# A change to a kernel

A Trainium2 kernel in raw Bass. Each change is traced through the code before it is run; then its result is given, and at the end why.

## The inputs

From the reference program:

~~~python
kernel_name = 'mk_seq_preln_d1_jaxref_r4_826e3a'
_drawn_inputs = setup_inputs
def setup_inputs(seed: int=0):
    np.random.seed(seed)
    _w = jnp.asarray
    def _L0_attn_setup():
        import jax, jax.numpy as jnp
        import numpy as np
        import math
        B, N, E, D = (4, 2048, 256, 64)
        key = jax.random.key(seed)
        kx, kq, kk, kv, ko = jax.random.split(key, 5)
        x = jax.random.normal(kx, (B, N, E), dtype=jnp.float32)
        wq = jnp.sign(jax.random.normal(kq, (D, E), dtype=jnp.float32)) / math.sqrt(E)
        wk = jnp.sign(jax.random.normal(kk, (D, E), dtype=jnp.float32)) / math.sqrt(E)
        wv = jnp.sign(jax.random.normal(kv, (D, E), dtype=jnp.float32)) / math.sqrt(E)
        wo = jnp.sign(jax.random.normal(ko, (E, D), dtype=jnp.float32)) / math.sqrt(D)
        return {'x': x, 'wq': wq, 'wk': wk, 'wv': wv, 'wo': wo}
    _L0_attn_in = _L0_attn_setup()
    def _L0_ffn_setup():
        import jax, jax.numpy as jnp
        import numpy as np
        import math
        BETA = 0.9
        THRESHOLD = 1.0
        NUM_STEPS = 5
        ALPHA = 2.0
        @jax.custom_vjp
        def spike_fn(u):
            return (u > 0).astype(u.dtype)
        def _spike_fwd(u):
            return (spike_fn(u), u)
        def _spike_bwd(u, g):
            s = jnp.pi / 2.0 * ALPHA * u
            return (g * (ALPHA / 2.0) / (1.0 + s * s),)
        spike_fn.defvjp(_spike_fwd, _spike_bwd)
        key = jax.random.key(seed)
        k1, k2, k3 = jax.random.split(key, 3)
        n_embd = 256
        x = jax.random.normal(k1, (4, 512, n_embd), dtype=jnp.float32)
        W_fc = jax.random.normal(k2, (4 * n_embd, n_embd), dtype=jnp.float32) / math.sqrt(n_embd)
        W_proj = jax.random.normal(k3, (n_embd, 4 * n_embd), dtype=jnp.float32) / math.sqrt(4 * n_embd)
        return {'x': x, 'W_fc': W_fc, 'W_proj': W_proj}
    _L0_ffn_in = _L0_ffn_setup()
    _d = {'L0_attn_x': _L0_attn_in['x'], 'L0_attn_wq': _L0_attn_in['wq'], 'L0_attn_wk': _L0_attn_in['wk'], 'L0_attn_wv': _L0_attn_in['wv'], 'L0_attn_wo': _L0_attn_in['wo'], 'L0_ffn_W_fc': _L0_ffn_in['W_fc'], 'L0_ffn_W_proj': _L0_ffn_in['W_proj']}
    _x0 = _d['L0_attn_x']
    _d['L0_attn_x'] = jax.random.normal(jax.random.fold_in(jax.random.key(seed), 1), (8, 1024, 256), dtype=_x0.dtype)
    del _x0
    return _d
def setup_inputs(seed=0):
    import zlib
    import numpy as np
    out = dict(_drawn_inputs(seed))
    spreads = {}
    factors = {}
    for name, (base, spread) in spreads.items():
        noise = np.random.default_rng([zlib.crc32(name.encode()), seed]).standard_normal(out[name].shape)
        drawn = base * np.exp(spread * noise) if base else spread * noise
        out[name] = jnp.asarray(drawn.astype(out[name].dtype))
    for name, factor in factors.items():
        out[name] = (out[name] * factor).astype(out[name].dtype)
    return out
~~~

## The kernel

This version passes the check below. Parts that the changes do not touch are left out, as marked.

~~~python
import concourse.bass as bass
from concourse import mybir
from contextlib import ExitStack
import math
import numpy as np
BATCHES, SEQ, EMB, HEAD, HID = 8, 1024, 256, 64, 1024
P = 128
GROUP = 512
TILES = GROUP // P
GROUPS = BATCHES * SEQ // GROUP
PER_BATCH = SEQ // GROUP
EC = EMB // P
FC = HID // P
GE = TILES * EMB
RING = 4
EPS = 1e-5
ATT_SCALE = math.sqrt(3.0 / HEAD)
BETA, THRESHOLD, NUM_STEPS = 0.9, 1.0, 5
UNROLL = 4
FIRST = 1
LOOPS = (GROUPS - 3 - FIRST) // UNROLL
LAST = FIRST + UNROLL * LOOPS
def spike_counts(y):
    y, one = np.float32(y), np.float32(1.0)
    mem, count = np.float32(0.0), 0
# ... lines 26 to 33 left out
        low, high = (int(np.float32(v).view(np.int32)) for v in (0.01, 4.0))
# ... lines 35 to 42 left out
def build(nc, x, w_kv, w_qq, w_o, w_up, w_down, out):
    f32, f32r = mybir.dt.float32, mybir.dt.float32r
    ACT, ALU = mybir.ActivationFunctionType, mybir.AluOpType
    THETA = spike_thresholds()
    x_d = x.rearrange("(g p t) e -> g p (t e)", p=P, t=TILES)
    out_d = out.rearrange("(g p t) e -> g p (t e)", p=P, t=TILES)
    with ExitStack() as ctx:
        def sb(name, shape, dt=f32):
            return ctx.enter_context(nc.sbuf_tensor(name, shape, dt))
        def bank(name):
            return ctx.enter_context(nc.psum_tensor(name, [P, 512], f32))
        def sem(name):
            return ctx.enter_context(nc.semaphore(name))
# ... lines 56 to 60 left out
        wup_h, wup_l = (sb(f"wup_{s}", [P, EC, HID], f32r) for s in "hl")
        wdn_h, wdn_l = (sb(f"wdn_{s}", [P, FC, EMB], f32r) for s in "hl")
        ident = sb("ident", [P, P])
        xs = sb("xs", [P, RING, GE])
        x1 = sb("x1", [P, RING, GE])
        xn = sb("xn", [P, GE])
        x2n = sb("x2n", [P, GE])
        xnT_h, xnT_l = (sb(f"xnT_{s}", [P, 2, EC, GROUP], f32r) for s in "hl")
        x2T_h, x2T_l = (sb(f"x2T_{s}", [P, 2, EC, GROUP], f32r) for s in "hl")
        qT = sb("qT", [P, 2, GROUP], f32r)
# ... lines 71 to 76 left out
        hid = sb("hid", [P, 4, GROUP])
        hid_h, hid_l = (sb(f"hid_{s}", [P, 2, FC, GROUP], f32r) for s in "hl")
        wup_raw = hid[:, :, :].rearrange("p s n -> p (s n)")
        wdn_raw = x1[:, 2:4, :].rearrange("p s n -> p (s n)")
# ... lines 81 to 84 left out
        ve = [sb(f"ve{n}", [P, TILES]) for n in (1, 2)]
        rstd = [sb(f"rstd{n}", [P, TILES]) for n in (1, 2)]
        neg_half = sb("neg_half", [P, TILES])
        hid_ps = [bank(f"hid_ps{n}") for n in range(2)]
        y_ps = [bank(f"y_ps{n}") for n in range(2)]
        work_ps = [bank(f"work_ps{n}") for n in range(2)]
        kv_ps = bank("kv_ps")
        e_ps = bank("e_ps")
        def turn_banks(r, n):
            return {1: hid_ps, 2: hid_ps}.get(n, work_ps) if isinstance(r, int) else work_ps
        def turn2_banks(r, n):
            return {0: y_ps}.get(n, work_ps) if isinstance(r, int) else work_ps
        def q_bank(r, n):
            return {0: work_ps[1]}.get(n, work_ps[0]) if isinstance(r, int) else work_ps[0]
# ... lines 99 to 103 left out
        x1_free = [sem(f"x1_free{n}") for n in range(RING)]
        w_loaded = {n: sem(f"w_loaded_{n}") for n in ("kv", "qq", "o", "up", "down")}
        ident_zero, ident_ready, half_ready = sem("ident_zero"), sem("ident_ready"), sem("half_ready")
        wkv_high, wkv_ready = sem("wkv_high"), sem("wkv_ready")
        wqq_high, wqq_ready = sem("wqq_high"), sem("wqq_ready")
        wup_high, wup_ready = sem("wup_high"), sem("wup_ready")
        wdn_high, wdn_ready = sem("wdn_high"), sem("wdn_ready")
        stats_done = [sem(f"stats{n}_done") for n in (1, 2)]
        moments_ready = [sem(f"moments{n}_ready") for n in (1, 2)]
        aggregated = [sem(f"moments{n}_aggregated") for n in (1, 2)]
        rstd_ready = [sem(f"rstd{n}_ready") for n in (1, 2)]
        norm_ready = [sem("xn_ready"), sem("x2n_ready")]
        norm_turned = [sem("xn_turned"), sem("x2n_turned")]
        xnT_high, xnT_ready = sem("xnT_high"), sem("xnT_ready")
        x2T_high, x2T_ready = sem("x2T_high"), sem("x2T_ready")
        kvT_done, kvT_ready = sem("kvT_done"), sem("kvT_ready")
# ... lines 120 to 123 left out
        att_done, x1_ready = sem("att_done"), sem("x1_ready")
        up_done, relu_done, hid_done = sem("up_done"), sem("relu_done"), sem("hid_done")
        hid_high, hid_ready = sem("hid_high"), sem("hid_ready")
        y_done, count_step, out_ready = sem("y_done"), sem("count_step"), sem("out_ready")
        last_y_done, last_step = sem("last_y_done"), sem("last_step")
# ... lines 129 to 132 left out
        def upto(r, n, per=1, plus=0):
            return counted(r, per * n + plus, per * UNROLL)
        def upto_batches(r, n):
            return counted(r, n // PER_BATCH, UNROLL // PER_BATCH)
        def upto_slot(r, n):
            return counted(r, 16 * (n // RING + 1), 16 * UNROLL // RING)
        def steps(eng, step):
            for i in range(0, FIRST):
                step(0, i)
            with eng.Fori(0, LOOPS) as r:
                for j in range(UNROLL):
                    step(r, FIRST + j)
            for i in range(LAST, GROUPS + 1):
                step(0, i)
        def there(r, n):
            return not isinstance(r, int) or 0 <= n < GROUPS
        def is_first(r, i):
            return isinstance(r, int) and i == 0
        def is_last(r, n):
            return isinstance(r, int) and n == GROUPS - 1
        def lane(r, n, which):
            return 1 if isinstance(r, int) and n == 1 else which
        def closes_batch(n):
            return n % PER_BATCH == PER_BATCH - 1
        block = ctx.enter_context(nc.Block())
        @block.sync
        def _(sp):
            def load(r, n):
                if there(r, n - RING):
                    sp.wait_ge(x1_ready, upto(r, n - RING + 1))
                sp.dma_start(xs[:, n % RING, :], x_d[r * UNROLL + n, :, :]).then_inc(x_loaded[n % RING], 16)
            def store(r, n):
                sp.wait_ge(out_ready, upto(r, n + 1, 2))
                sp.dma_start(out_d[r * UNROLL + n, :, :], x1[:, n % RING, :]).then_inc(x1_free[n % RING], 16)
            def store_last(first, end):
                sp.wait_ge(last_step, end * (NUM_STEPS + 1))
                n, cols = GROUPS - 1, slice(first * EMB, end * EMB)
                sp.dma_start(out_d[n, :, cols], x1[:, n % RING, cols]).then_inc(x1_free[n % RING], 16)
            def step(r, i):
                if there(r, i + RING + 1):
                    load(r, i + RING + 1)
                if there(r, i - 1):
                    store(r, i - 1)
            for pair, loaded in enumerate((first_pair_loaded, x_loaded[0])):
                cols = slice(pair * GE // 2, (pair + 1) * GE // 2)
                sp.dma_start(xs[:, 0, cols], x_d[0, :, cols]).then_inc(loaded, 16)
            sp.dma_start(wkv_raw[:, :], w_kv).then_inc(w_loaded["kv"], 16)
            load(0, 1)
            sp.dma_start(wqq_raw[:, :], w_qq).then_inc(w_loaded["qq"], 16)
            sp.dma_start(wo2[:, :], w_o).then_inc(w_loaded["o"], 16)
            load(0, 2)
            sp.dma_start(wup_raw, w_up).then_inc(w_loaded["up"], 16)
            sp.dma_start(wdn_raw, w_down).then_inc(w_loaded["down"], 16)
            load(0, 3)
            for i in range(-1, FIRST):
                step(0, i)
            loops = (GROUPS - RING - 1 - FIRST) // UNROLL
            with sp.Fori(0, loops) as r:
                for j in range(UNROLL):
                    step(r, FIRST + j)
            for i in range(FIRST + UNROLL * loops, GROUPS):
                step(0, i)
            store_last(0, 2)
            store_last(2, 3)
            store_last(3, 4)
            for n, s in enumerate(x1_free):
                sp.wait_ge(s, 16 * (GROUPS // RING + 1 + 2 * (n == (GROUPS - 1) % RING)))
        @block.gpsimd
        def _(pool):
            nc.gpsimd.memset(ident[:, :], 0.0).then_inc(ident_zero, 1)
            nc.gpsimd.memset(neg_half[:, :], -0.5).then_inc(half_ready, 1)
            pool.wait_ge(ident_zero, 1)
            nc.gpsimd.affine_select(out=ident[:, :], in_=ident[:, :], compare_op=ALU.not_equal, fill=1.0, base=0,
                                    pattern=[[-1, P]], channel_multiplier=1).then_inc(ident_ready, 1)
            pool.wait_ge(half_ready, 1)
            def inverse_deviation(r, n, which):
                pool.wait_ge(moments_ready[which], upto(r, n + 1))
                b = lane(r, n, which)
                nc.gpsimd.tensor_tensor(rstd[b][:, :], ve[b][:, :], neg_half[:, :], ALU.pow)\
                    .then_inc(rstd_ready[which], 1)
            def low_half_of_weights(out_high, raw, high, low, ready, h):
                pool.wait_ge(out_high, h + 1)
                chunks = slice(h * high.shape[1] // 2, (h + 1) * high.shape[1] // 2)
                nc.gpsimd.tensor_tensor(low[:, chunks, :], raw.rearrange("p (k n) -> p k n", k=low.shape[1])[:, chunks, :],
                                        high[:, chunks, :].bitcast(f32), ALU.subtract).then_inc(ready, 1)
            def low_half(r, i, c):
                pool.wait_ge(hid_high, upto(r, i, FC, c + 1))
                nc.gpsimd.tensor_tensor(hid_l[:, i % 2, c, :], hid[:, c % 4, :], hid_h[:, i % 2, c, :].bitcast(f32),
                                        ALU.subtract).then_inc(hid_ready, 1)
            def step(r, i):
                for c in range(FC):
                    if c == 1 and there(r, i + 3) and not is_first(r, i):
                        inverse_deviation(r, i + 3, 0)
                    if c == 4 and there(r, i + 1):
                        inverse_deviation(r, i + 1, 1)
                    if there(r, i):
                        low_half(r, i, c)
            inverse_deviation(0, 0, 0)
            inverse_deviation(0, 1, 0)
            inverse_deviation(0, 2, 0)
            low_half_of_weights(wup_high, wup_raw, wup_h, wup_l, wup_ready, 0)
            low_half_of_weights(wup_high, wup_raw, wup_h, wup_l, wup_ready, 1)
            low_half_of_weights(wdn_high, wdn_raw, wdn_h, wdn_l, wdn_ready, 0)
            inverse_deviation(0, 0, 1)
            low_half_of_weights(wdn_high, wdn_raw, wdn_h, wdn_l, wdn_ready, 1)
            inverse_deviation(0, 3, 0)
            steps(pool, step)
        @block.scalar
        def _(act):
            def high_half_of_weights(loaded, raw, high, out_high):
                act.wait_ge(loaded, 16)
                nc.scalar.activation(high[:, :, :], raw, ACT.Copy).then_inc(out_high, 1)
            def half_of_columns(loaded, raw, high, out_high, h):
                act.wait_ge(loaded, 16)
                chunks = slice(h * high.shape[1] // 2, (h + 1) * high.shape[1] // 2)
                nc.scalar.activation(high[:, chunks, :], raw.rearrange("p (k n) -> p k n", k=high.shape[1])[:, chunks, :],
                                     ACT.Copy).then_inc(out_high, 1)
            def rectify(r, i, c):
                act.wait_ge(up_done, upto(r, i, FC, c + 1))
# ... lines 252 to 262 left out
            def kvT_out(r, n):
                act.wait_ge(kvT_done, upto(r, n + 1))
                if there(r, n - 1):
                    act.wait_ge(kv_turned, upto(r, n))
                nc.scalar.activation(kvT[:, :], kv_bank(r, n)[:, :], ACT.Copy).then_inc(kvT_ready, 1)
            def kv_high_half(r, n):
                act.wait_ge(kv_turned, upto(r, n + 1))
                if there(r, n - 1):
                    act.wait_ge(energy_done, upto(r, n))
                src = kv_bank(r, n)[:, :].rearrange("p (a d) -> p a d", d=HEAD)
                dst = kv[:, :, :, 0, :].rearrange("p t s d -> p (t s) d")
                nc.scalar.activation(dst, src, ACT.Copy).then_inc(kv_high, 1)
            def q_high_half(r, n):
                act.wait_ge(q_done, upto(r, n + 1))
                if there(r, n - 2):
                    act.wait_ge(att_done, upto(r, n - 1))
                nc.scalar.activation(qT[:, n % 2, :], q_bank(r, n)[:, :], ACT.Copy).then_inc(q_high, 1)
            def energy_first_half(r, n):
                act.wait_ge(energy_done, upto(r, n + 1))
                if there(r, n - PER_BATCH):
                    act.wait_ge(energy_ready, upto_batches(r, n - 1))
                nc.scalar.activation(energy_half[:, :], e_ps[:, 0:HEAD], ACT.Copy, scale=ATT_SCALE)\
                    .then_inc(energy_out, 1)
            def eo_high_half(r, n):
                act.wait_ge(eo_done, upto_batches(r, n + 1))
                if there(r, n - 2):
                    act.wait_ge(att_done, upto(r, n - 1))
                nc.scalar.activation(eo_h[:, :], e_ps[:, 0:EMB], ACT.Copy).then_inc(eo_high, 1)
            def xnT_high_half(r, n):
                act.wait_ge(norm_turned[0], upto(r, n + 1))
                if there(r, n - 2):
                    act.wait_ge(q_done, upto(r, n - 1))
                    act.wait_ge(kvT_done, upto(r, n - 1))
                for k in range(EC):
                    nc.scalar.activation(xnT_h[:, n % 2, k, :], turn_banks(r, n)[k][:, :], ACT.Copy).then_inc(xnT_high, 1)
            def x2T_high_half(r, n):
                act.wait_ge(norm_turned[1], upto(r, n + 1))
                if there(r, n - 2):
                    act.wait_ge(up_done, upto(r, n - 1, FC))
                for k in range(EC):
                    nc.scalar.activation(x2T_h[:, n % 2, k, :], turn2_banks(r, n)[k][:, :], ACT.Copy).then_inc(x2T_high, 1)
# ... lines 304 to 328 left out
            high_half_of_weights(w_loaded["qq"], wqq_raw[:, :], wqq_h, wqq_high)
            xnT_high_half(0, 0)
            xnT_high_half(0, 1)
            half_of_columns(w_loaded["up"], wup_raw, wup_h, wup_high, 0)
            kvT_out(0, 0)
            kv_high_half(0, 0)
            kvT_out(0, 1)
            q_high_half(0, 0)
            kv_high_half(0, 1)
            half_of_columns(w_loaded["up"], wup_raw, wup_h, wup_high, 1)
            energy_first_half(0, PER_BATCH - 1)
            q_high_half(0, 1)
            eo_high_half(0, PER_BATCH - 1)
            xnT_high_half(0, 2)
            half_of_columns(w_loaded["down"], wdn_raw, wdn_h, wdn_high, 0)
            kvT_out(0, 2)
            q_high_half(0, 2)
            kv_high_half(0, 2)
            half_of_columns(w_loaded["down"], wdn_raw, wdn_h, wdn_high, 1)
            x2T_high_half(0, 0)
            steps(act, step)
        @block.vector
        def _(dve):
            def as_f32(half):
                return half.bitcast(f32)
# ... lines 354 to 356 left out
            def low_half_of_weights(out_high, raw, high, low, ready):
                dve.wait_ge(out_high, 1)
                nc.vector.tensor_tensor(low[:, :, :], raw.rearrange("p (k n) -> p k n", k=low.shape[1]),
                                        as_f32(high[:, :, :]), ALU.subtract).then_inc(ready, 1)
            def kv_low_half(r, n):
                dve.wait_ge(kv_high, upto(r, n + 1))
                src = kv_bank(r, n)[:, :].rearrange("p (a d) -> p a d", d=HEAD)
                high = kv[:, :, :, 0, :].rearrange("p t s d -> p (t s) d")
                low = kv[:, :, :, 1, :].rearrange("p t s d -> p (t s) d")
                nc.vector.tensor_tensor(low, src, as_f32(high), ALU.subtract).then_inc(kv_ready, 1)
            def moments(r, n, which):
                b = lane(r, n, which)
                if there(r, n - 1) and b == which:
                    dve.wait_ge(norm_ready[which], upto(r, n, 2))
                if isinstance(r, int) and which == 1 and n == 0:
                    dve.wait_ge(norm_ready[0], 4)
                for t in range(TILES):
                    if t == TILES // 2 and isinstance(r, int) and n == 0 and which == 0:
                        dve.wait_ge(x_loaded[0], 16)
                    last = nc.vector.bn_stats(stat[b][:, t, :], (xs, x1)[which][:, n % RING, t * EMB:(t + 1) * EMB])
                last.then_inc(stats_done[which], 1)
                dve.wait_ge(stats_done[which], upto(r, n + 1))
                nc.vector.memset(credit[:, 1 + RING + which:2 + RING + which], 0.0)
                for t in range(TILES):
                    last = nc.vector.bn_aggr(mv[b][:, t, :], stat[b][:, t, :])
                last.then_inc(aggregated[which], 1)
                dve.wait_ge(aggregated[which], upto(r, n + 1))
                nc.vector.tensor_scalar(ve[b][:, :], mv[b][:, :, 1], EPS, None, ALU.add)\
                    .then_inc(moments_ready[which], 1)
            def normalise(r, n, which):
                b = lane(r, n, which)
                dve.wait_ge(rstd_ready[which], upto(r, n + 1))
                if there(r, n - 1) and b == which:
                    dve.wait_ge(norm_turned[which], upto(r, n))
                if isinstance(r, int) and which == 1 and n == 0:
                    dve.wait_ge(norm_turned[0], 2)
                for t in range(TILES):
                    cols = slice(t * EMB, (t + 1) * EMB)
                    last = nc.vector.tensor_scalar((xn, x2n)[b][:, cols], (xs, x1)[which][:, n % RING, cols],
                                                   mv[b][:, t, 0:1], rstd[b][:, t:t + 1],
                                                   ALU.subtract, ALU.mult)
                    if t % 2:
                        last.then_inc(norm_ready[which], 1)
            def residual(r, n):
                dve.wait_ge(att_done, upto(r, n + 1))
                dve.wait_ge(x1_free[n % RING], upto_slot(r, n))
                for k in range(2):
                    cols = slice(k * 512, (k + 1) * 512)
                    last = nc.vector.tensor_tensor(x1[:, n % RING, cols], work_ps[k][:, :], xs[:, n % RING, cols],
                                                   ALU.add)
                last.then_inc(x1_ready, 1)
                dve.wait_ge(x1_ready, upto(r, n + 1))
            def xnT_low_half(r, n):
                for k in range(EC):
                    dve.wait_ge(xnT_high, upto(r, n, EC, k + 1))
                    last = nc.vector.tensor_tensor(xnT_l[:, n % 2, k, :], turn_banks(r, n)[k][:, :],
                                                   as_f32(xnT_h[:, n % 2, k, :]), ALU.subtract)
                last.then_inc(xnT_ready, 1)
            def x2T_low_half(r, n):
                for k in range(EC):
                    dve.wait_ge(x2T_high, upto(r, n, EC, k + 1))
                    last = nc.vector.tensor_tensor(x2T_l[:, n % 2, k, :], turn2_banks(r, n)[k][:, :],
                                                   as_f32(x2T_h[:, n % 2, k, :]), ALU.subtract)
                last.then_inc(x2T_ready, 1)
            def q_low_half(r, n):
                dve.wait_ge(q_high, upto(r, n + 1))
                nc.vector.tensor_tensor(qT[HEAD:P, n % 2, :], q_bank(r, n)[HEAD:P, :],
                                        as_f32(qT[HEAD:P, n % 2, :]), ALU.subtract).then_inc(q_ready, 1)
            def energy_sum(r, n):
                dve.wait_ge(energy_out, upto_batches(r, n + 1))
                if there(r, n - PER_BATCH):
                    dve.wait_ge(eo_done, upto_batches(r, n - 1))
                for twice in range(2):
                    last = nc.vector.scalar_tensor_tensor(energy[:, twice, :], e_ps[:, HEAD:P], ATT_SCALE,
                                                          energy_half[:, :], ALU.mult, ALU.add)
                last.then_inc(energy_ready, 1)
            def eo_low_half(r, n):
                dve.wait_ge(eo_high, upto_batches(r, n + 1))
                nc.vector.tensor_tensor(eo_l[:, :], e_ps[:, 0:EMB], as_f32(eo_h[:, :]), ALU.subtract)\
                    .then_inc(eo_ready, 1)
            PAIR_OPS = 2 * (NUM_STEPS + 1)
            COUNTED = PAIR_OPS - 2
            def spikes(r, n, pair, ops):
                for o in ops:
                    level, a = o // 2, o % 2
                    y = y_ps[pair][:, a * EMB:(a + 1) * EMB]
                    acc = cnt[:, pair, a, :]
                    cols = slice((2 * pair + a) * EMB, (2 * pair + a + 1) * EMB)
                    if o == 0:
                        dve.wait_ge(y_done, upto(r, n, 2, pair + 1))
                        if pair:
                            dve.wait_ge(out_ready, upto(r, n, 2, 1))
                    if 2 <= o < PAIR_OPS - 1:
                        dve.wait_ge(count_step, upto(r, n, 2 * COUNTED, pair * COUNTED + o - 1))
                    if o == PAIR_OPS - 1:
                        dve.wait_ge(y_free, upto(r, n, 2, pair + 3))
                    if level == 0:
                        nc.vector.tensor_scalar(acc, y, THETA[0], None, ALU.is_gt).then_inc(count_step, 1)
                    elif level < NUM_STEPS:
                        nc.vector.scalar_tensor_tensor(acc, y, THETA[level], acc, ALU.is_gt, ALU.add)\
                            .then_inc(y_free if o == PAIR_OPS - 3 else count_step, 1)
                    else:
                        nc.vector.scalar_tensor_tensor(x1[:, n % RING, cols], acc, 1.0 / NUM_STEPS,
                                                       x1[:, n % RING, cols], ALU.mult, ALU.add)\
                            .then_inc(out_ready if o == PAIR_OPS - 1 else count_step, 1)
            def last_spikes(t):
                cols = slice(t * EMB, (t + 1) * EMB)
                acc, mine = cnt[:, t // 2, t % 2, :], x1[:, (GROUPS - 1) % RING, cols]
                y = last_banks[t][:, 0:EMB]
                dve.wait_ge(last_y_done, t + 1)
                dve.wait_ge(out_ready, 2 * (GROUPS - 1))
                nc.vector.tensor_scalar(acc, y, THETA[0], None, ALU.is_gt).then_inc(last_step, 1)
                for level in range(1, NUM_STEPS):
                    dve.wait_ge(last_step, t * (NUM_STEPS + 1) + level)
                    nc.vector.scalar_tensor_tensor(acc, y, THETA[level], acc, ALU.is_gt, ALU.add)\
                        .then_inc(last_step, 1)
                dve.wait_ge(last_step, t * (NUM_STEPS + 1) + NUM_STEPS)
                nc.vector.scalar_tensor_tensor(mine, acc, 1.0 / NUM_STEPS, mine, ALU.mult, ALU.add)\
                    .then_inc(last_step, 1)
            def first_moments(r, n):
                if isinstance(r, int) and n == 0:
                    dve.wait_ge(first_pair_loaded, 16)
                else:
                    dve.wait_ge(x_loaded[n % RING], upto_slot(r, n))
                moments(r, n, 0)
            def step(r, i):
# ... lines 483 to 486 left out
                if there(r, i + 2) and closes_batch(i + 2):
                    energy_sum(r, i + 2)
                if there(r, i + 3) and not is_first(r, i):
                    normalise(r, i + 3, 0)
                if there(r, i + 2) and closes_batch(i + 2):
                    eo_low_half(r, i + 2)
                if there(r, i + 1):
# ... lines 494 to 501 left out
                if there(r, i - 1):
                    spikes(r, i - 1, 0, range(0, PAIR_OPS // 2))
                if there(r, i + 1):
                    normalise(r, i + 1, 1)
                if there(r, i - 1):
                    spikes(r, i - 1, 0, range(PAIR_OPS // 2, PAIR_OPS))
                if there(r, i + 1):
# ... lines 509 to 513 left out
            first_moments(0, 0)
            low_half_of_weights(wkv_high, wkv_raw[:, :], wkv_h, wkv_l, wkv_ready)
            first_moments(0, 1)
            normalise(0, 0, 0)
            normalise(0, 1, 0)
            xnT_low_half(0, 0)
            xnT_low_half(0, 1)
            low_half_of_weights(wqq_high, wqq_raw[:, :], wqq_h, wqq_l, wqq_ready)
            first_moments(0, 2)
            kv_low_half(0, 0)
            normalise(0, 2, 0)
            kv_low_half(0, 1)
            q_low_half(0, 0)
            energy_sum(0, PER_BATCH - 1)
            q_low_half(0, 1)
            eo_low_half(0, PER_BATCH - 1)
            xnT_low_half(0, 2)
            residual(0, 0)
            moments(0, 0, 1)
            q_low_half(0, 2)
            normalise(0, 0, 1)
            kv_low_half(0, 2)
            x2T_low_half(0, 0)
            first_moments(0, 3)
            normalise(0, 3, 0)
            steps(dve, step)
        @block.tensor
        def _(pe):
# ... lines 542 to 547 left out
            def keep_warm(rounds, idle=y_ps[1]):
                with pe.Fori(0, rounds) as _:
                    for _ in range(UNROLL):
                        nc.tensor.transpose(idle[:, 0:P], ident[:, :], ident[:, :])
            def turn_first(r, n):
                if isinstance(r, int) and n == 2:
                    pe.wait_ge(xnT_ready, 2)
                if n >= 3 or not isinstance(r, int):
                    pe.wait_ge(x1_ready, upto(r, n - 1))
                for t in range(TILES):
                    if t % 2 == 0:
                        pe.wait_ge(norm_ready[0], upto(r, n, 2, t // 2 + 1))
                    for k in range(EC):
                        at = t * EMB + k * P
                        last = nc.tensor.transpose(turn_banks(r, n)[k][:, t * P:(t + 1) * P],
                                                   (xn, x2n)[lane(r, n, 0)][:, at:at + P], ident[:, :])
                last.then_inc(norm_turned[0], 1)
            def turn_second(r, n):
                if there(r, n + 2) and turn2_banks(r, n) is work_ps:
                    pe.wait_ge(xnT_ready, upto(r, n + 3))
                for t in range(TILES):
                    if t % 2 == 0:
                        pe.wait_ge(norm_ready[1], upto(r, n, 2, t // 2 + 1))
                    for k in range(EC):
                        at = t * EMB + k * P
                        last = nc.tensor.transpose(turn2_banks(r, n)[k][:, t * P:(t + 1) * P], x2n[:, at:at + P],
                                                   ident[:, :])
                last.then_inc(norm_turned[1], 1)
            def project_kv(r, n):
                pe.wait_ge(xnT_ready, upto(r, n + 1))
                if there(r, n - 2):
                    pe.wait_ge(kv_ready, upto(r, n))
                if isinstance(r, int) and n == 0:
                    pe.wait_ge(wkv_ready, 1)
                for k in range(EC):
                    last = three(kv_bank(r, n)[:, :], (wkv_h[:, k, :], wkv_l[:, k, :]),
                                 (xnT_h[:, n % 2, k, :], xnT_l[:, n % 2, k, :]), k == 0, k == EC - 1)
                last.then_inc(kvT_done, 1)
            def turn_kv(r, n):
                pe.wait_ge(kvT_ready, upto(r, n + 1))
                for t in range(TILES):
                    cols = slice(t * P, (t + 1) * P)
                    last = nc.tensor.transpose(kv_bank(r, n)[:, cols], kvT[:, cols], ident[:, :])
                last.then_inc(kv_turned, 1)
            def project_q(r, n):
                if isinstance(r, int) and n < 3:
                    pe.wait_ge(xnT_ready, n + 1)
                    pe.wait_ge(wqq_ready, 1)
                    if n == 2:
                        pe.wait_ge(x1_ready, 1)
                else:
                    pe.wait_ge(x2T_ready, upto(r, n - 1))
                for k in range(EC):
                    last = three(q_bank(r, n)[:, :], (wqq_h[:, k, :], wqq_l[:, k, :]),
                                 (xnT_h[:, n % 2, k, :], xnT_l[:, n % 2, k, :]), k == 0, k == EC - 1)
                last.then_inc(q_done, 1)
            def energy_sum(r, n):
                pe.wait_ge(kv_ready, upto(r, n + 1))
                if not closes_batch(n):
                    if there(r, n - PER_BATCH):
                        pe.wait_ge(eo_ready, upto_batches(r, n))
                for t in range(TILES):
                    flat = [kv[:, t, s, :, :].rearrange("p h d -> p (h d)") for s in range(2)]
                    last = mm(e_ps[:, 0:P], flat[1], flat[0], start=(t == 0 and not closes_batch(n)),
                              stop=(t == TILES - 1 and closes_batch(n)))
                last.then_inc(energy_done, 1)
# ... lines 614 to 697 left out
            turn_first(0, 1)
            keep_warm(1)
            project_kv(0, 0)
            project_kv(0, 1)
            turn_kv(0, 0)
            project_q(0, 0)
            turn_kv(0, 1)
            energy_sum(0, 0)
            project_q(0, 1)
            energy_sum(0, 1)
            turn_first(0, 2)
            energy_times_wo(0, PER_BATCH - 1)
            keep_warm(1)
            attend(0, 0)
            project_kv(0, 2)
            project_q(0, 2)
            turn_kv(0, 2)
            keep_warm(3)
            turn_second(0, 0)
            energy_sum(0, 2)
            keep_warm(3, work_ps[1])
            steps(pe, step)
def kernel(L0_attn_x, L0_attn_wq, L0_attn_wk, L0_attn_wv, L0_attn_wo, L0_ffn_W_fc, L0_ffn_W_proj):
    import concourse.bacc as bacc
    from concourse.bass_utils import run_bass_kernel_spmd
    def chunks(w):
        rows, n = w.shape
# ... lines 725 to 736 left out
    args = [nc.dram_tensor(f"{n}_dram", a.shape, mybir.dt.float32, kind="ExternalInput").ap()
            for n, a in arrays.items()]
    out = nc.dram_tensor("out_dram", (BATCHES * SEQ, EMB), mybir.dt.float32, kind="ExternalOutput").ap()
# ... lines 740 to 743 left out
~~~

## The check

Each version is built for the chip and then run in the instruction-level simulator with its race detector on. The run must end, and the outputs must be finite and agree with the reference within bounds. A version can fail by a data race, a semaphore race, a deadlock, NaN or inf, wrong values, a read of memory that it has not written, or a refusal by the build. The simulator fills memory that was never written with NaN and refuses most reads of bytes that still belong to an earlier tile.

## Change 1, to the kernel above

~~~diff
--- before.py
+++ after.py
@@ -61,10 +61,11 @@
         wup_h, wup_l = (sb(f"wup_{s}", [P, EC, HID], f32r) for s in "hl")
         wdn_h, wdn_l = (sb(f"wdn_{s}", [P, FC, EMB], f32r) for s in "hl")
         ident = sb("ident", [P, P])
+        averager = sb("averager", [P, P])
         xs = sb("xs", [P, RING, GE])
         x1 = sb("x1", [P, RING, GE])
         xn = sb("xn", [P, GE])
-        x2n = sb("x2n", [P, GE])
+        xn_1 = sb("xn_1", [P, GE])
         xnT_h, xnT_l = (sb(f"xnT_{s}", [P, 2, EC, GROUP], f32r) for s in "hl")
         x2T_h, x2T_l = (sb(f"x2T_{s}", [P, 2, EC, GROUP], f32r) for s in "hl")
         qT = sb("qT", [P, 2, GROUP], f32r)
@@ -85,6 +86,8 @@
         ve = [sb(f"ve{n}", [P, TILES]) for n in (1, 2)]
         rstd = [sb(f"rstd{n}", [P, TILES]) for n in (1, 2)]
         neg_half = sb("neg_half", [P, TILES])
+        theta = sb("theta", [P, NUM_STEPS])
+        bound = sb("bound", [P, RING, TILES, NUM_STEPS])
         hid_ps = [bank(f"hid_ps{n}") for n in range(2)]
         y_ps = [bank(f"y_ps{n}") for n in range(2)]
         work_ps = [bank(f"work_ps{n}") for n in range(2)]
@@ -104,6 +107,8 @@
         x1_free = [sem(f"x1_free{n}") for n in range(RING)]
         w_loaded = {n: sem(f"w_loaded_{n}") for n in ("kv", "qq", "o", "up", "down")}
         ident_zero, ident_ready, half_ready = sem("ident_zero"), sem("ident_ready"), sem("half_ready")
+        averager_ready, theta_ready, bound_ready = sem("averager_ready"), sem("theta_ready"), sem("bound_ready")
+        wup_mean, wup_centred = sem("wup_mean"), sem("wup_centred")
         wkv_high, wkv_ready = sem("wkv_high"), sem("wkv_ready")
         wqq_high, wqq_ready = sem("wqq_high"), sem("wqq_ready")
         wup_high, wup_ready = sem("wup_high"), sem("wup_ready")
@@ -111,9 +116,9 @@
         stats_done = [sem(f"stats{n}_done") for n in (1, 2)]
         moments_ready = [sem(f"moments{n}_ready") for n in (1, 2)]
         aggregated = [sem(f"moments{n}_aggregated") for n in (1, 2)]
-        rstd_ready = [sem(f"rstd{n}_ready") for n in (1, 2)]
-        norm_ready = [sem("xn_ready"), sem("x2n_ready")]
-        norm_turned = [sem("xn_turned"), sem("x2n_turned")]
+        rstd_ready = sem("rstd_ready")
+        norm_ready = sem("xn_ready")
+        turned = [sem("xn_turned"), sem("x1_turned")]
         xnT_high, xnT_ready = sem("xnT_high"), sem("xnT_ready")
         x2T_high, x2T_ready = sem("x2T_high"), sem("x2T_ready")
         kvT_done, kvT_ready = sem("kvT_done"), sem("kvT_ready")
@@ -201,15 +206,18 @@
         def _(pool):
             nc.gpsimd.memset(ident[:, :], 0.0).then_inc(ident_zero, 1)
             nc.gpsimd.memset(neg_half[:, :], -0.5).then_inc(half_ready, 1)
+            nc.gpsimd.memset(averager[:, :], 1.0 / EMB).then_inc(averager_ready, 1)
+            for level in range(NUM_STEPS):
+                nc.gpsimd.memset(theta[:, level:level + 1], THETA[level]).then_inc(theta_ready, 1)
             pool.wait_ge(ident_zero, 1)
             nc.gpsimd.affine_select(out=ident[:, :], in_=ident[:, :], compare_op=ALU.not_equal, fill=1.0, base=0,
                                     pattern=[[-1, P]], channel_multiplier=1).then_inc(ident_ready, 1)
             pool.wait_ge(half_ready, 1)
-            def inverse_deviation(r, n, which):
-                pool.wait_ge(moments_ready[which], upto(r, n + 1))
-                b = lane(r, n, which)
+            def inverse_deviation(r, n):
+                pool.wait_ge(moments_ready[0], upto(r, n + 1))
+                b = lane(r, n, 0)
                 nc.gpsimd.tensor_tensor(rstd[b][:, :], ve[b][:, :], neg_half[:, :], ALU.pow)\
-                    .then_inc(rstd_ready[which], 1)
+                    .then_inc(rstd_ready, 1)
             def low_half_of_weights(out_high, raw, high, low, ready, h):
                 pool.wait_ge(out_high, h + 1)
                 chunks = slice(h * high.shape[1] // 2, (h + 1) * high.shape[1] // 2)
@@ -222,28 +230,25 @@
             def step(r, i):
                 for c in range(FC):
                     if c == 1 and there(r, i + 3) and not is_first(r, i):
-                        inverse_deviation(r, i + 3, 0)
-                    if c == 4 and there(r, i + 1):
-                        inverse_deviation(r, i + 1, 1)
+                        inverse_deviation(r, i + 3)
                     if there(r, i):
                         low_half(r, i, c)
-            inverse_deviation(0, 0, 0)
-            inverse_deviation(0, 1, 0)
-            inverse_deviation(0, 2, 0)
+            inverse_deviation(0, 0)
+            inverse_deviation(0, 1)
+            inverse_deviation(0, 2)
             low_half_of_weights(wup_high, wup_raw, wup_h, wup_l, wup_ready, 0)
             low_half_of_weights(wup_high, wup_raw, wup_h, wup_l, wup_ready, 1)
             low_half_of_weights(wdn_high, wdn_raw, wdn_h, wdn_l, wdn_ready, 0)
-            inverse_deviation(0, 0, 1)
             low_half_of_weights(wdn_high, wdn_raw, wdn_h, wdn_l, wdn_ready, 1)
-            inverse_deviation(0, 3, 0)
+            inverse_deviation(0, 3)
             steps(pool, step)
         @block.scalar
         def _(act):
             def high_half_of_weights(loaded, raw, high, out_high):
                 act.wait_ge(loaded, 16)
                 nc.scalar.activation(high[:, :, :], raw, ACT.Copy).then_inc(out_high, 1)
-            def half_of_columns(loaded, raw, high, out_high, h):
-                act.wait_ge(loaded, 16)
+            def half_of_columns(loaded, count, raw, high, out_high, h):
+                act.wait_ge(loaded, count)
                 chunks = slice(h * high.shape[1] // 2, (h + 1) * high.shape[1] // 2)
                 nc.scalar.activation(high[:, chunks, :], raw.rearrange("p (k n) -> p k n", k=high.shape[1])[:, chunks, :],
                                      ACT.Copy).then_inc(out_high, 1)
@@ -289,14 +294,14 @@
                     act.wait_ge(att_done, upto(r, n - 1))
                 nc.scalar.activation(eo_h[:, :], e_ps[:, 0:EMB], ACT.Copy).then_inc(eo_high, 1)
             def xnT_high_half(r, n):
-                act.wait_ge(norm_turned[0], upto(r, n + 1))
+                act.wait_ge(turned[0], upto(r, n + 1))
                 if there(r, n - 2):
                     act.wait_ge(q_done, upto(r, n - 1))
                     act.wait_ge(kvT_done, upto(r, n - 1))
                 for k in range(EC):
                     nc.scalar.activation(xnT_h[:, n % 2, k, :], turn_banks(r, n)[k][:, :], ACT.Copy).then_inc(xnT_high, 1)
             def x2T_high_half(r, n):
-                act.wait_ge(norm_turned[1], upto(r, n + 1))
+                act.wait_ge(turned[1], upto(r, n + 1))
                 if there(r, n - 2):
                     act.wait_ge(up_done, upto(r, n - 1, FC))
                 for k in range(EC):
@@ -329,22 +334,22 @@
             high_half_of_weights(w_loaded["qq"], wqq_raw[:, :], wqq_h, wqq_high)
             xnT_high_half(0, 0)
             xnT_high_half(0, 1)
-            half_of_columns(w_loaded["up"], wup_raw, wup_h, wup_high, 0)
+            half_of_columns(wup_centred, 2, wup_raw, wup_h, wup_high, 0)
             kvT_out(0, 0)
             kv_high_half(0, 0)
             kvT_out(0, 1)
             q_high_half(0, 0)
             kv_high_half(0, 1)
-            half_of_columns(w_loaded["up"], wup_raw, wup_h, wup_high, 1)
+            half_of_columns(wup_centred, 4, wup_raw, wup_h, wup_high, 1)
             energy_first_half(0, PER_BATCH - 1)
             q_high_half(0, 1)
             eo_high_half(0, PER_BATCH - 1)
             xnT_high_half(0, 2)
-            half_of_columns(w_loaded["down"], wdn_raw, wdn_h, wdn_high, 0)
+            half_of_columns(w_loaded["down"], 16, wdn_raw, wdn_h, wdn_high, 0)
             kvT_out(0, 2)
             q_high_half(0, 2)
             kv_high_half(0, 2)
-            half_of_columns(w_loaded["down"], wdn_raw, wdn_h, wdn_high, 1)
+            half_of_columns(w_loaded["down"], 16, wdn_raw, wdn_h, wdn_high, 1)
             x2T_high_half(0, 0)
             steps(act, step)
         @block.vector
@@ -364,12 +369,30 @@
                 high = kv[:, :, :, 0, :].rearrange("p t s d -> p (t s) d")
                 low = kv[:, :, :, 1, :].rearrange("p t s d -> p (t s) d")
                 nc.vector.tensor_tensor(low, src, as_f32(high), ALU.subtract).then_inc(kv_ready, 1)
+            def centre_weights(h):
+                cols = slice(h * HID // 2, (h + 1) * HID // 2)
+                dve.wait_ge(wup_mean, h + 1)
+                rows = wup_raw.rearrange("p (k n) -> p k n", k=EC)
+                for k in range(EC):
+                    nc.vector.tensor_tensor(rows[:, k, cols], rows[:, k, cols], (y_ps[1], e_ps)[h][:, :], ALU.subtract)\
+                        .then_inc(wup_centred, 1)
+            def bounds(r, n):
+                dve.wait_ge(moments_ready[1], upto(r, n + 1))
+                if isinstance(r, int) and n == 0:
+                    dve.wait_ge(theta_ready, NUM_STEPS)
+                nc.vector.tensor_tensor(bound[:, n % RING, :, :],
+                                        theta[:, :].rearrange("p (o l) -> p o l", o=1).broadcast_to([P, TILES, NUM_STEPS]),
+                                        ve[1][:, :].rearrange("p (t o) -> p t o", o=1).broadcast_to([P, TILES, NUM_STEPS]),
+                                        ALU.mult).then_inc(bound_ready, 1)
             def moments(r, n, which):
                 b = lane(r, n, which)
                 if there(r, n - 1) and b == which:
-                    dve.wait_ge(norm_ready[which], upto(r, n, 2))
+                    if which == 0:
+                        dve.wait_ge(norm_ready, upto(r, n, 2))
+                    else:
+                        dve.wait_ge(bound_ready, upto(r, n))
                 if isinstance(r, int) and which == 1 and n == 0:
-                    dve.wait_ge(norm_ready[0], 4)
+                    dve.wait_ge(norm_ready, 4)
                 for t in range(TILES):
                     if t == TILES // 2 and isinstance(r, int) and n == 0 and which == 0:
                         dve.wait_ge(x_loaded[0], 16)
@@ -383,20 +406,18 @@
                 dve.wait_ge(aggregated[which], upto(r, n + 1))
                 nc.vector.tensor_scalar(ve[b][:, :], mv[b][:, :, 1], EPS, None, ALU.add)\
                     .then_inc(moments_ready[which], 1)
-            def normalise(r, n, which):
-                b = lane(r, n, which)
-                dve.wait_ge(rstd_ready[which], upto(r, n + 1))
-                if there(r, n - 1) and b == which:
-                    dve.wait_ge(norm_turned[which], upto(r, n))
-                if isinstance(r, int) and which == 1 and n == 0:
-                    dve.wait_ge(norm_turned[0], 2)
+            def normalise(r, n):
+                b = lane(r, n, 0)
+                dve.wait_ge(rstd_ready, upto(r, n + 1))
+                if there(r, n - 1) and b == 0:
+                    dve.wait_ge(turned[0], upto(r, n))
                 for t in range(TILES):
                     cols = slice(t * EMB, (t + 1) * EMB)
-                    last = nc.vector.tensor_scalar((xn, x2n)[b][:, cols], (xs, x1)[which][:, n % RING, cols],
+                    last = nc.vector.tensor_scalar((xn, xn_1)[b][:, cols], xs[:, n % RING, cols],
                                                    mv[b][:, t, 0:1], rstd[b][:, t:t + 1],
                                                    ALU.subtract, ALU.mult)
                     if t % 2:
-                        last.then_inc(norm_ready[which], 1)
+                        last.then_inc(norm_ready, 1)
             def residual(r, n):
                 dve.wait_ge(att_done, upto(r, n + 1))
                 dve.wait_ge(x1_free[n % RING], upto_slot(r, n))
@@ -443,6 +464,7 @@
                     acc = cnt[:, pair, a, :]
                     cols = slice((2 * pair + a) * EMB, (2 * pair + a + 1) * EMB)
                     if o == 0:
+                        dve.wait_ge(bound_ready, upto(r, n + 1))
                         dve.wait_ge(y_done, upto(r, n, 2, pair + 1))
                         if pair:
                             dve.wait_ge(out_ready, upto(r, n, 2, 1))
@@ -450,10 +472,12 @@
                         dve.wait_ge(count_step, upto(r, n, 2 * COUNTED, pair * COUNTED + o - 1))
                     if o == PAIR_OPS - 1:
                         dve.wait_ge(y_free, upto(r, n, 2, pair + 3))
+                    if level < NUM_STEPS:
+                        over = bound[:, n % RING, 2 * pair + a, level:level + 1]
                     if level == 0:
-                        nc.vector.tensor_scalar(acc, y, THETA[0], None, ALU.is_gt).then_inc(count_step, 1)
+                        nc.vector.tensor_scalar(acc, y, over, None, ALU.is_gt).then_inc(count_step, 1)
                     elif level < NUM_STEPS:
-                        nc.vector.scalar_tensor_tensor(acc, y, THETA[level], acc, ALU.is_gt, ALU.add)\
+                        nc.vector.scalar_tensor_tensor(acc, y, over, acc, ALU.is_gt, ALU.add)\
                             .then_inc(y_free if o == PAIR_OPS - 3 else count_step, 1)
                     else:
                         nc.vector.scalar_tensor_tensor(x1[:, n % RING, cols], acc, 1.0 / NUM_STEPS,
@@ -463,12 +487,14 @@
                 cols = slice(t * EMB, (t + 1) * EMB)
                 acc, mine = cnt[:, t // 2, t % 2, :], x1[:, (GROUPS - 1) % RING, cols]
                 y = last_banks[t][:, 0:EMB]
+                over = bound[:, (GROUPS - 1) % RING, t, :]
+                dve.wait_ge(bound_ready, GROUPS)
                 dve.wait_ge(last_y_done, t + 1)
                 dve.wait_ge(out_ready, 2 * (GROUPS - 1))
-                nc.vector.tensor_scalar(acc, y, THETA[0], None, ALU.is_gt).then_inc(last_step, 1)
+                nc.vector.tensor_scalar(acc, y, over[:, 0:1], None, ALU.is_gt).then_inc(last_step, 1)
                 for level in range(1, NUM_STEPS):
                     dve.wait_ge(last_step, t * (NUM_STEPS + 1) + level)
-                    nc.vector.scalar_tensor_tensor(acc, y, THETA[level], acc, ALU.is_gt, ALU.add)\
+                    nc.vector.scalar_tensor_tensor(acc, y, over[:, level:level + 1], acc, ALU.is_gt, ALU.add)\
                         .then_inc(last_step, 1)
                 dve.wait_ge(last_step, t * (NUM_STEPS + 1) + NUM_STEPS)
                 nc.vector.scalar_tensor_tensor(mine, acc, 1.0 / NUM_STEPS, mine, ALU.mult, ALU.add)\
@@ -487,7 +513,7 @@
                 if there(r, i + 2) and closes_batch(i + 2):
                     energy_sum(r, i + 2)
                 if there(r, i + 3) and not is_first(r, i):
-                    normalise(r, i + 3, 0)
+                    normalise(r, i + 3)
                 if there(r, i + 2) and closes_batch(i + 2):
                     eo_low_half(r, i + 2)
                 if there(r, i + 1):
@@ -502,7 +528,7 @@
                 if there(r, i - 1):
                     spikes(r, i - 1, 0, range(0, PAIR_OPS // 2))
                 if there(r, i + 1):
-                    normalise(r, i + 1, 1)
+                    bounds(r, i + 1)
                 if there(r, i - 1):
                     spikes(r, i - 1, 0, range(PAIR_OPS // 2, PAIR_OPS))
                 if there(r, i + 1):
@@ -514,14 +540,16 @@
             first_moments(0, 0)
             low_half_of_weights(wkv_high, wkv_raw[:, :], wkv_h, wkv_l, wkv_ready)
             first_moments(0, 1)
-            normalise(0, 0, 0)
-            normalise(0, 1, 0)
+            normalise(0, 0)
+            normalise(0, 1)
             xnT_low_half(0, 0)
             xnT_low_half(0, 1)
             low_half_of_weights(wqq_high, wqq_raw[:, :], wqq_h, wqq_l, wqq_ready)
+            centre_weights(0)
+            centre_weights(1)
             first_moments(0, 2)
             kv_low_half(0, 0)
-            normalise(0, 2, 0)
+            normalise(0, 2)
             kv_low_half(0, 1)
             q_low_half(0, 0)
             energy_sum(0, PER_BATCH - 1)
@@ -529,13 +557,13 @@
             eo_low_half(0, PER_BATCH - 1)
             xnT_low_half(0, 2)
             residual(0, 0)
+            x2T_low_half(0, 0)
             moments(0, 0, 1)
+            bounds(0, 0)
             q_low_half(0, 2)
-            normalise(0, 0, 1)
             kv_low_half(0, 2)
-            x2T_low_half(0, 0)
             first_moments(0, 3)
-            normalise(0, 3, 0)
+            normalise(0, 3)
             steps(dve, step)
         @block.tensor
         def _(pe):
@@ -549,6 +577,14 @@
                 with pe.Fori(0, rounds) as _:
                     for _ in range(UNROLL):
                         nc.tensor.transpose(idle[:, 0:P], ident[:, :], ident[:, :])
+            def mean_of_weights(h):
+                cols = slice(h * HID // 2, (h + 1) * HID // 2)
+                pe.wait_ge(averager_ready, 1)
+                pe.wait_ge(w_loaded["up"], 16)
+                rows = wup_raw.rearrange("p (k n) -> p k n", k=EC)
+                for k in range(EC):
+                    last = mm((y_ps[1], e_ps)[h][:, :], averager[:, :], rows[:, k, cols], start=(k == 0), stop=(k == EC - 1))
+                last.then_inc(wup_mean, 1)
             def turn_first(r, n):
                 if isinstance(r, int) and n == 2:
                     pe.wait_ge(xnT_ready, 2)
@@ -556,23 +592,22 @@
                     pe.wait_ge(x1_ready, upto(r, n - 1))
                 for t in range(TILES):
                     if t % 2 == 0:
-                        pe.wait_ge(norm_ready[0], upto(r, n, 2, t // 2 + 1))
+                        pe.wait_ge(norm_ready, upto(r, n, 2, t // 2 + 1))
                     for k in range(EC):
                         at = t * EMB + k * P
                         last = nc.tensor.transpose(turn_banks(r, n)[k][:, t * P:(t + 1) * P],
-                                                   (xn, x2n)[lane(r, n, 0)][:, at:at + P], ident[:, :])
-                last.then_inc(norm_turned[0], 1)
+                                                   (xn, xn_1)[lane(r, n, 0)][:, at:at + P], ident[:, :])
+                last.then_inc(turned[0], 1)
             def turn_second(r, n):
                 if there(r, n + 2) and turn2_banks(r, n) is work_ps:
                     pe.wait_ge(xnT_ready, upto(r, n + 3))
+                pe.wait_ge(x1_ready, upto(r, n + 1))
                 for t in range(TILES):
-                    if t % 2 == 0:
-                        pe.wait_ge(norm_ready[1], upto(r, n, 2, t // 2 + 1))
                     for k in range(EC):
                         at = t * EMB + k * P
-                        last = nc.tensor.transpose(turn2_banks(r, n)[k][:, t * P:(t + 1) * P], x2n[:, at:at + P],
-                                                   ident[:, :])
-                last.then_inc(norm_turned[1], 1)
+                        last = nc.tensor.transpose(turn2_banks(r, n)[k][:, t * P:(t + 1) * P],
+                                                   x1[:, n % RING, at:at + P], ident[:, :])
+                last.then_inc(turned[1], 1)
             def project_kv(r, n):
                 pe.wait_ge(xnT_ready, upto(r, n + 1))
                 if there(r, n - 2):
@@ -698,10 +733,13 @@
             turn_first(0, 1)
             keep_warm(1)
             project_kv(0, 0)
+            mean_of_weights(0)
             project_kv(0, 1)
+            mean_of_weights(1)
             turn_kv(0, 0)
             project_q(0, 0)
             turn_kv(0, 1)
+            pe.wait_ge(wup_centred, 4)
             energy_sum(0, 0)
             project_q(0, 1)
             energy_sum(0, 1)
@@ -711,11 +749,10 @@
             attend(0, 0)
             project_kv(0, 2)
             project_q(0, 2)
+            turn_second(0, 0)
             turn_kv(0, 2)
-            keep_warm(3)
-            turn_second(0, 0)
+            keep_warm(3, work_ps[1])
             energy_sum(0, 2)
-            keep_warm(3, work_ps[1])
             steps(pe, step)
 def kernel(L0_attn_x, L0_attn_wq, L0_attn_wk, L0_attn_wv, L0_attn_wo, L0_ffn_W_fc, L0_ffn_W_proj):
     import concourse.bacc as bacc
~~~

### Trace

1. The diff, hunk by hunk.
- Buffers: `averager` [P,128] is added; `x2n` becomes `xn_1`; `theta` [P,5] and `bound` [P,4,4,5] are new.
- Semaphores: `averager_ready`, `theta_ready`, `bound_ready`, `wup_mean` and `wup_centred` are new. `rstd_ready` and `norm_ready` become single; `norm_turned` becomes `turned`.
- Pool: memsets of `averager` and `theta`; the second `inverse_deviation` lane goes.
- ACT: `half_of_columns` takes a count: `wup_centred` 2 and 4 for up, 16 for down.
- DVE: `centre_weights` and `bounds` are added; `normalise` serves only the first norm. The spikes compare with `bound`, and `x2T_low_half(0, 0)` moves earlier.
- PE: `mean_of_weights` writes `y_ps[1]` and `e_ps`; `turn_second` reads `x1`. The prologue is reordered, with a wait on `wup_centred` 4.

2. Is the algebra meant to be exact? Each column of W_up loses its mean over 256 embedding rows, so raw `x1` gives the centred product. The names `relu_done` and `hid_done` suggest a squared rectifier, though `rectify` is left out. With a square, the missing factor is 1/ve, and y > theta*ve matches `bound`. The averager holds 1/256, and two accumulating matmuls over k cover 256 rows, so every output partition gets the mean. `mm` is left out, so its flags are not judged here.

3. New memory. `averager` adds 512 bytes per partition, `theta` 20 and `bound` 320. That growth is small, so no sum is formed. The [P,1] bounds lie in SBUF as fp32 pointer scalars, which the Trainium skill's VectorE page allows. The `y` operand is the only PSUM input of each compare. `centre_weights` likewise has one SBUF and one PSUM input.

4. Who writes the new names first? `averager` is memset by Pool, and PE waits `averager_ready` 1. The five memsets of `theta` give 5, and `bounds(0, 0)` waits `theta_ready` 5. `bound` slot 0 is written before `spikes` waits `bound_ready` n+1. `xn_1` is written by `normalise(0, 1)` before `turn_first(0, 1)`, which waits `norm_ready` 3 and then 4.

5. The shared lane 1. `first_moments(0, 1)` uses `ve[1]` and `mv[1]`, and `inverse_deviation(0, 1)` writes `rstd[1]`. `moments(0, 0, 1)` reuses the first two, and it waits `norm_ready` 4, which follows both halves of group 1's normalise. That in turn follows Pool's `rstd_ready` 2. For n = 1, `moments` waits `bound_ready` 1 before it rewrites `ve[1]`; a middle n = 6 waits for 6, and n = 15 for 15. These reuses are closed.

6. The banks of the means. `mean_of_weights(0)` fills `y_ps[1]` and `mean_of_weights(1)` fills `e_ps`. DVE reads them after `wup_mean` 1 and 2. PE's next printed writer of `e_ps`, `energy_sum(0, 0)`, follows `pe.wait_ge(wup_centred, 4)`. The next `keep_warm(1)` on `y_ps[1]` is later still. No bank conflict arises between the means and those reads.

7. The centring of `wup_raw`, run by hand. `wup_raw` is viewed as "p (k n)", k = 2, n = 1024. `centre_weights(0)` has cols 0:512 and `centre_weights(1)` has cols 512:1024. Each increments once per k:
- `wup_centred` 1: rows[:, 0, 0:512]
- 2: rows[:, 1, 0:512]
- 3: rows[:, 0, 512:1024]
- 4: rows[:, 1, 512:1024]
The mean matmul of h reads only its own columns, in both k. PE's second mean therefore does not touch what `centre_weights(0)` writes.

8. Which part does ACT read at count 2? Is it the first column half? `half_of_columns(wup_centred, 2, wup_raw, wup_h, wup_high, 0)` computes `slice(h * high.shape[1] // 2, (h + 1) * high.shape[1] // 2)`. `wup_h` has shape [P, EC, HID], so shape[1] = 2 and the slice is 0:1. The index is `[:, chunks, :]`, hence k = 0 with all 1024 columns. The bytes rows[:, 0, 512:1024] are within the read, and they are centred only by increment 3.

9. Could something else order increment 3 before that read? Ahead of it ACT has `xnT_high_half(0, 1)`, which waits `turned[0]` 2. That depends on the normalise of group 1, before any centring on DVE. `kvT_done` and the later waits come after the read in ACT's stream. In the other direction, the third write waits `wup_mean` 2, from PE after `project_kv(0, 1)`. That call waits `xnT_ready` 2, which depends on ACT's xnT copies, ahead of the weight copy. None of these printed waits needs `wup_high`. The write of rows[:, 0, 512:1024] is therefore unordered against ACT's read, in either direction.

10. Does the second half share the fault? It waits for 4, when all four writes are done, and reads k = 1. That part is sound. Pool's low half of chunk 0 waits only `wup_high` 1, and so inherits the same unordered access to rows[:, 0, 512:1024]. If the high half were taken before centring and the low half after, their sum would still carry the centred value approximately, but the accesses remain unordered.

11. Can a deadlock come before it? DVE reaches `centre_weights` after `wqq_ready`. PE reaches both means using `xnT_ready` 1 and 2, which DVE has already issued. ACT waits for count 2, which DVE supplies without ACT's next steps. PE's wait for 4 sits after `turn_kv(0, 0)`, `project_q(0, 0)` and `turn_kv(0, 1)`; these need `kvT_ready` and `wqq_ready`, both supplied. No cycle appears.

12. The later prologue. `turn_second(0, 0)` writes `y_ps` after `x1_ready` 1. ACT's `x2T_high_half(0, 0)` waits `turned[1]` 1, and the earlier DVE low half waits `x2T_high` 1 and 2. ACT's preceding kv work needs `turn_kv(0, 2)` and `energy_done` 2, both free of DVE's later items. `keep_warm(3, work_ps[1])` follows the `x1_ready` wait, so residual 0 has read that bank. In `turn_second`, `x1` is read after `x1_ready` n+1. The final spike write follows `y_done`, downstream of the up projection, whose body is left out.

13. Weighing. The printed lines leave one definite fault: ACT's copy of k = 0 waits for two column-half increments, while its second 512 columns need the third. This access pair is unordered on every schedule and sits early in the prologue. Wrong values could also follow, but the race detector should meet the overlap first. The forecast is a data race on `wup_raw`.

Verdict before the run: it fails with a data race (chance of passing: 4 in 100).

### Result

The version failed with a data race.

~~~text
RaceCondition: Single-core race (core 0)
WRITE(hid) without proper synchronization with prior op READ(hid) which is Activation instruction #7, but this WRITE is only synchronized with Activation instructions through #6.
Prior Instruction I-442 : ACT Activation wait:S[wup_centred]>=2 out=[dt.float32r@wup_h_set:[[2048, 128], [1, 1024]]] in=[dt.float32@hid_set:[[2048, 128], [1, 1024]], 0, 1, 0] func=ActivationFunctionType.Copy  update:S[wup_high]++1
Current Instruction I-1270 : DVE TensorTensor wait:S[wup_mean]>=2 out=[dt.float32@hid_set+512:[[2048, 128], [1, 512]]] in=[dt.float32@hid_set+512:[[2048, 128], [1, 512]], dt.float32@e_ps_set:[[512, 128], [1, 512]]] op=AluOpType.subtract  update:S[wup_centred]++1
~~~

## Trying a fix

Step 8 found this. Activation I-442 waits `wup_centred` >= 2 and reads k = 0, all 1024 columns of `hid`; DVE I-1270 rewrites columns 512 onward after `wup_mean` >= 2 and gives increment 3. The repair tried here makes the first-half copy count three.

~~~diff
--- before.py
+++ after.py
@@ -335,5 +335,5 @@
             xnT_high_half(0, 0)
             xnT_high_half(0, 1)
-            half_of_columns(wup_centred, 2, wup_raw, wup_h, wup_high, 0)
+            half_of_columns(wup_centred, 3, wup_raw, wup_h, wup_high, 0)
             kvT_out(0, 0)
             kv_high_half(0, 0)
~~~

Increments 1 and 3 cover both column halves of k = 0, so the copy follows every write it overlaps; Pool's subtraction follows through `wup_high`. Increment 4 touches only k = 1. The longer wait needs `mean_of_weights(1)`, which rests on `xnT_ready` 2, supplied by ACT copies already issued, so no cycle shows. What remains is a hidden second fault in the reordered prologue, in the left-out banks, or in values near the scaled thresholds. Chance of passing: 82 in 100.

The patched version passed the check.

The pass, in the simulator and not on a chip, confirms that a count of 3 orders both column halves of k = 0 before the copy. It cures the fault: the copy now also waits for the third write, and through it for the second mean. The order of pieces in `centre_weights` could be mended instead. The forecast credits `xnT_ready` to ACT copies; DVE gives it: `last.then_inc(xnT_ready, 1)`, after subtractions that wait for those copies.

## Why change 1 failed

The deciding rule comes from the code: the count must cover every write to the bytes read, unless another wait orders that write against the read. In the kernel before the change no engine rewrote these bytes between the load and the copy, so `act.wait_ge(loaded, 16)` sufficed.

The Trainium skill's architecture page calls unsynced concurrent access a real hazard. A chip could likewise copy raw weights in place of centred ones into part of `wup_h`. Pool's later subtraction starts from centred weights, so the sum of the two halves would still be near the centred value; the printed lines do not settle how far the outputs would move.

The trace in hindsight. Steps 7 to 9 decided it, and they hold: the four increments, the slice 0:1 over 1024 columns, and the missing order between the third write and ACT's copy.

Step 2's squared rectifier was inferred from names, and step 2 also left the flags of `mm` unjudged. Steps 11 and 12 argued against a deadlock and leaned partly on bodies left out. The patched version keeps all of that code and passes, which supports those readings in the simulator only. Step 10 is wrong that Pool's low half of chunk 0 waits only for `wup_high` 1 and inherits the unordered access. Pool first runs `inverse_deviation(0, 2)`, which waits for `moments_ready[0]` 3. DVE gives that count in `first_moments(0, 2)`, after `centre_weights(1)` in its in-order queue, so Pool's read followed all four writes even in change 1. Only ACT's copy was unordered.

To carry over. When an in-place rewrite of a buffer is counted piece by piece, list which slice each increment finishes, and compare it with the slice each waiter reads; a split by columns and a split by chunks can have equal counts and different bytes.
